# A change to a kernel

A Trainium2 kernel in raw Bass. Each change is traced through the code before it is run; then its result is given, and at the end why.

## The inputs

From the reference program:

~~~python
kernel_name = 'mk_flamingo_gated_d4_seqx_r8_73b3b2'
~~~

The reference program's inputs, by name, type and shape:

~~~text
x: float32 [8, 128, 512]
ctx_4096: float32 [8, 128, 512]
mask_Bx1x4096_ff1: float32 [8, 1, 512]
g_xattn: float32 [4]
g_ffn: float32 [4]
L0_xattn_Wq: float32 [64, 128]
L0_xattn_bq: float32 [64]
L0_xattn_Wk: float32 [64, 128]
L0_xattn_bk: float32 [64]
L0_xattn_Wv: float32 [64, 128]
L0_xattn_bv: float32 [64]
L0_xattn_Wo: float32 [128, 64]
L0_xattn_bo: float32 [128]
L0_ffn_w1: float32 [1376, 512]
L0_ffn_w2: float32 [1376, 512]
L0_ffn_w3: float32 [512, 1376]
L1_ffn_W_org: float32 [512, 512]
L1_ffn_lora_down: float32 [8, 512, 64]
L1_ffn_lora_up: float32 [8, 64, 512]
L1_ffn_lora_keys: float32 [8, 128]
L1_ffn_Wq: float32 [128, 512]
L2_xattn_Wq: float32 [1536, 512]
L2_xattn_Wk: float32 [384, 512]
L2_xattn_Wv: float32 [384, 512]
L2_xattn_Wo: float32 [512, 1536]
L2_ffn_W_base: float32 [512, 512]
L2_ffn_b_base: float32 [512]
L2_ffn_W_router: float32 [8, 512]
L2_ffn_A: float32 [8, 16, 512]
L2_ffn_B: float32 [8, 512, 16]
L3_xattn_wq: float32 [512, 512]
L3_xattn_wk: float32 [128, 512]
L3_xattn_wv: float32 [128, 512]
L3_xattn_wo: float32 [512, 512]
L3_xattn_ln_w: float32 [512]
L3_ffn_w_gate: float32 [1376, 512]
L3_ffn_w_up: float32 [1376, 512]
L3_ffn_w_down: float32 [512, 1376]
~~~

## The kernel

This version passes the check below. Parts that the changes do not touch are left out, as marked.

~~~python
from contextlib import ExitStack
import numpy as np
import concourse.bass as bass
from concourse import mybir
F32 = mybir.dt.float32
F16 = mybir.dt.float16
BF16 = mybir.dt.bfloat16
U32 = mybir.dt.uint32
ALU = mybir.AluOpType
ACT = mybir.ActivationFunctionType
AX = mybir.AxisListType
P = 128
NB = 8
D = 512
KT = D // P
EPS = 1e-5
def after(eng, sem, value):
    eng.wait_ge(sem, value)
    if not isinstance(value, int):
        eng.sem_inc(PASSED[str(eng.engine)], 1)
PASSED = {}
class Chip:
# ... lines 23 to 25 left out
        sb = self.sb
        self.x = sb("x_res", [P, NB, D])
        self.ctx_n = sb("ctx_nat", [P, NB, D])
        self.ctx_t = sb("ctx_tr", [P, KT, NB * P])
# ... lines 30 to 34 left out
        self.tanh_g = sb("tanh_g", [P, 8])
# ... lines 36 to 51 left out
    def sb(self, name, shape, dt=F32, ctx=None):
        return (ctx or self.ctx).enter_context(self.nc.sbuf_tensor(name, shape, dt))
    def sem(self, name, ctx=None):
        if ctx is None:
            return self.ctx.enter_context(self.nc.semaphore(name))
# ... lines 57 to 68 left out
    def x_at(self, b):
        return self.x[:, bass.ds(b, 1), :].rearrange("p a n -> p (a n)")
def row_stats(chip, dve, b, s_x, updates):
    after(dve, s_x, updates)
    chip.nc.vector.bn_stats(chip.ln_stats[:, bass.ds(b, 1), :], chip.x_at(b)).then_inc(chip.ln_sems["stats_ready"], 1)
def layernorm_all(chip, tag, transposed, loads=None, rms=False, prepare=None, scratch=None):
# ... lines 75 to 79 left out
    with ExitStack() as ctx:
        if transposed:
            hn = scratch if scratch is not None else chip.sb("ln_h" + tag, [P, 2, D], F32, ctx)
            ps = ctx.enter_context(nc.psum_tensor("ln_ps" + tag, [P, 2, D], F32))
# ... lines 84 to 170 left out
def load_inputs(chip):
    nc, a = chip.nc, chip.args
    with ExitStack() as ctx:
        ones = chip.sb("ones_f", [P, P], F32, ctx)
        with nc.Block() as block:
            @block.sync
            def _(sp):
# ... lines 178 to 180 left out
                sp.dma_start(chip.ctx_n[:, :, :], a["ctx"].rearrange("b p n -> p b n")).then_inc(chip.s_ctx, 16)
# ... lines 182 to 193 left out
            def _(act):
                act.wait_ge(chip.s_in, 16 * 3)
                nc.scalar.activation(chip.tanh_g[:], chip.gates[:], ACT.Tanh).then_inc(chip.s_tg, 1)
# ... lines 197 to 206 left out
def l0_attention(chip):
    nc, a = chip.nc, chip.args
    h_n = chip.hall[:, :].rearrange("p (b n) -> p b n", b=NB)
    with ExitStack() as ctx:
        sb = lambda n, s, d=F32: chip.sb("a0_" + n, s, d, ctx)
# ... lines 212 to 232 left out
        nmax = sb("neg_max", [P, P])
# ... lines 234 to 239 left out
        tmp = sb("tmp", [P, 2, D])
        s_w = sem("weights_landed")
        s_c = sem("consts_ready")
# ... lines 243 to 264 left out
        s_x = sem("x_updated")
# ... lines 266 to 270 left out
        with ExitStack() as pctx:
            ps = lambda n, s, d=F32: pctx.enter_context(nc.psum_tensor("a0_" + n, s, d))
# ... lines 273 to 277 left out
            with nc.Block() as block:
# ... lines 279 to 302 left out
                def _(pe):
# ... lines 304 to 306 left out
                    pe.sem_inc(s_raw, 2)
                    pe.sem_inc(s_qk, 2)
                    pe.sem_inc(s_or, 1)
                    pe.sem_inc(s_o, 1)
# ... lines 311 to 380 left out
                    def step(b, s, last=False):
                        n = b + 1
                        if not last:
                            proj(n, 0)
                            proj(n, 1)
                        scores_t(b, s, 0)
                        if not last:
                            proj(n, 2)
                        scores_t(b, s, 1)
                        pv(b, s, 0)
                        if not last:
                            proj(n, 3)
                        pv(b, s, 1)
                        scores_t(b, s, 2)
                        if not last:
                            v_proj(n)
                            scores(n, 1 - s, 0)
                        pv(b, s, 2)
                        pv(b, s, 3)
                        scores_t(b, s, 3)
                        if not last:
                            scores(n, 1 - s, 1)
                        pv(b, s, 4)
                        pv(b, s, 5)
                        if not last:
                            scores(n, 1 - s, 2)
                        pv(b, s, 6)
                        if not last:
                            scores(n, 1 - s, 3)
                        pv(b, s, 7)
                        if not last:
                            maxima_as_rows(n)
# ... lines 413 to 419 left out
                def _(act):
                    act.wait_ge(s_w, 16 * 7)
                    act.wait_ge(chip.s_ctx, 16 * (1 + KT))
                    def biased(b, g):
                        after(act, s_proj, b * 4 + (g + 1))
                        after(act, s_qk, b * 4 + (g + 1))
                        nc.scalar.activation(raw[:, g % 2, :], pproj[:, g % 2, :], ACT.Identity,
                                             bias=bqk[:, g:g + 1]).then_inc(s_raw, 1)
# ... lines 428 to 437 left out
                    def step(b, last=False):
                        if not last:
                            biased(b + 1, 0)
                            static_ctx(b + 1)
                            biased(b + 1, 1)
                        for k in range(H0):
                            exponentials(b, k)
                            if k in (1, 3) and not last:
                                biased(b + 1, 2 + k // 2)
                        after(act, s_pv, b * 8 + 8)
                        after(act, s_o, b + 1)
                        nc.scalar.copy(oraw[:, :], po[:, :]).then_inc(s_or, 1)
# ... lines 450 to 457 left out
                def _(dve):
# ... lines 459 to 462 left out
                    nc.vector.tensor_reduce(lo4, gv, AX.X, ALU.add).then_inc(s_c, 1)
# ... lines 464 to 469 left out
                    def second(b):
                        after(dve, s_or, b + 2)
                        nc.vector.reciprocal(rec[:, :], oraw[64:128, :]).then_inc(s_rec, 1)
# ... lines 473 to 475 left out
                    def first(b, s):
# ... lines 477 to 492 left out
                        for m in range(H0 // 2):
# ... lines 494 to 496 left out
                            nc.vector.tensor_reduce(to, psa[:, :, :].rearrange("p e (n j) -> p e n j", n=WN),
                                                    AX.X, ALU.max, negate=True).then_inc(s_max, 1)
# ... lines 499 to 508 left out
            with nc.Block() as block:
# ... lines 510 to 518 left out
                def _(pe):
                    pe.sem_inc(s_y, 2)
# ... lines 521 to 528 left out
                def _(dve):
                    dve.sem_inc(s_x, 2)
                    with dve.Fori(0, NB // 2) as pair:
                        for u in range(2):
# ... lines 533 to 538 left out
                            nc.vector.scalar_tensor_tensor(out=chip.x_at(b), in0=tmp[:, u, :],
                                                           scalar=chip.tanh_g[:, 0:1], in1=chip.x_at(b),
                                                           op0=ALU.mult, op1=ALU.add).then_inc(s_x, 1)
# ... lines 542 to 562 left out
def l0_ffn(chip):
# ... lines 564 to 576 left out
    with ExitStack() as ctx:
        sb = lambda n, s, d=F32: chip.sb("f0_" + n, s, d, ctx)
        sem = lambda n: chip.sem("f0_" + n, ctx)
        ps = lambda n, s, d=F32: ctx.enter_context(nc.psum_tensor("f0_" + n, s, d))
# ... lines 581 to 594 left out
        s_n = sem("normalized")
# ... lines 596 to 608 left out
        s_x = sem("x_updated")
# ... lines 610 to 627 left out
        with nc.Block() as block:
            @block.sync
            def _(sp):
                with sp.Fori(1, MT // 2) as i:
                    for u in range(2):
                        m = i * 2 + u
                        after(sp, s_sg, m * LEVELS - LEVELS)
                        sp.dma_start(wch[:, u, 0:D], w1[bass.ds(m * P, P), :]).then_inc(s_wl[u], 16)
                        sp.dma_start(wch[:, u, D:2 * D], w2[bass.ds(m * P, P), :]).then_inc(s_wl[u], 16)
                        sp.dma_start(wch[:, u, 2 * D:C], w3[:, bass.ds(m * D, D)]).then_inc(s_wl[u], 16)
# ... lines 638 to 643 left out
            def _(pe):
                pe.sem_inc(s_used, RING)
                pe.sem_inc(s_u, 2)
# ... lines 647 to 674 left out
                def step(m, u):
                    for k in range(LEVELS):
                        level(m + 1, k)
                        if k % 3 == 2:
                            gemm(m, u, k // 3)
                    for idx in (5, 6, 7):
                        gemm(m, u, idx)
                    transposed(m + 1, 0)
                    for idx in (8, 9, 10):
                        gemm(m, u, idx)
                    transposed(m + 1, 1)
                    for idx in range(11, 16):
                        gemm(m, u, idx)
# ... lines 688 to 702 left out
                step(0, 0)
                with pe.Fori(0, (MT - 3) // 2) as i:
                    for u in range(2):
                        step(i * 2 + (u + 1), 1 - u)
                step(MT - 2, 1)
# ... lines 708 to 712 left out
                for i in range(NB):
                    if i in (0, NB // 2):
                        pe.wait_ge(s_h, 2 * MT + 1 + i // (NB // 2))
                    if i >= 2:
                        pe.wait_ge(s_x, i - 1)
# ... lines 718 to 723 left out
            def _(act):
                act.sem_inc(s_sil, 2)
# ... lines 726 to 730 left out
                def w3_scaled(m, u):
                    after(act, s_used, m * LEVELS + (LEVELS + RING))
                    after(act, s_ams, m + 1)
                    for g in range((LAST3 if isinstance(m, int) and m == MT - 1 else D) // 64):
                        to = q3[:, bass.ds(m * D + 64 * g, 64)] if not isinstance(m, int) else \
# ... lines 736 to 746 left out
                def step(m, u):
                    silu(m, 0)
                    w3_scaled(m + 1, 1 - u)
                    stored(m + 1, 1 - u, 0)
                    stored(m + 1, 1 - u, 1)
                    silu(m, 1)
# ... lines 753 to 760 left out
                step(0, 0)
                with act.Fori(0, (MT - 3) // 2) as i:
                    for u in range(2):
                        step(i * 2 + (u + 1), 1 - u)
                step(MT - 2, 1)
# ... lines 766 to 771 left out
            def _(dve):
                dve.sem_inc(s_h, 2)
                def maxima(m, u, landed):
                    after(dve, s_wl[u], landed)
                    nc.vector.tensor_reduce(am[:, u, :], blocks(wch[:, u, :]), AX.X, ALU.max,
                                            apply_absolute_value=True).then_inc(s_am, 1)
                def normalized(m, u, first=False):
                    after(dve, s_am, m * 2 + 1)
                    nc.vector.tensor_scalar(rec[:, u, :], am[:, u, :], 1e-37, None, ALU.max).then_inc(s_am, 1)
                    after(dve, s_am, m * 2 + 2)
                    nc.vector.reciprocal(rec[:, u, :], rec[:, u, :]).then_inc(s_rec, 1)
                    if not first:
                        after(dve, s_q3, m - 1)
                    nc.vector.tensor_scalar(ams[:, u, :], am[:, u, :], CODE_UNIT, None, ALU.mult).then_inc(s_ams, 1)
                    after(dve, s_rec, m + 1)
                    nc.vector.tensor_tensor(blocks(wch[:, u, :]), blocks(wch[:, u, :]), per_block(rec[:, u, :], NBLK),
                                            ALU.mult).then_inc(s_n, 1)
# ... lines 789 to 802 left out
                def product(m, g):
# ... lines 804 to 806 left out
                    out = hid[0:r, m, g * D:(g + 1) * D] if isinstance(m, int) else \
                        hid[0:r, bass.ds(m, 1), g * D:(g + 1) * D].rearrange("p a n -> p (a n)")
                    nc.vector.tensor_tensor(out, pu[0:r, g, :], sil[0:r, g, :], ALU.mult).then_inc(s_h, 1)
                def step(m, u, landed, more=True):
                    sides(m + 1, 1 - u, range(0, 5))
                    if not (isinstance(m, int) and m == 0):
                        product(m - 1, 1)
                    sides(m + 1, 1 - u, range(5, LEVELS))
                    if more:
                        maxima(m + 2, u, landed)
                    scaled(m + 1, 1 - u)
                    if more:
                        normalized(m + 2, u)
                    product(m, 0)
                maxima(0, 0, 48)
                normalized(0, 0, first=True)
                sides(0, 0, range(LEVELS))
                maxima(1, 1, 48)
                scaled(0, 0, first=True)
                normalized(1, 1, first=True)
                step(0, 0, 96)
                with dve.Fori(0, (MT - 3) // 2) as i:
                    for u in range(2):
                        step(i * 2 + (u + 1), 1 - u, i * 48 + (96 + 48 * u))
                step(MT - 2, 1, None, more=False)
# ... lines 832 to 834 left out
                for b in range(NB):
                    dve.wait_ge(s_d, b + 1)
                    nc.vector.scalar_tensor_tensor(out=chip.x_at(b), in0=psum[:, b % 2, :], scalar=chip.tanh_g[:, 4:5],
                                                   in1=chip.x_at(b), op0=ALU.mult, op1=ALU.add).then_inc(s_x, 1)
                    row_stats(chip, dve, b, s_x, b + 1)
# ... lines 840 to 850 left out
def l2_attention_weights(chip):
    r = chip.regA
    q, kv = HEADS2 * HD2, KV2 * HD2
    o1 = KT * q
    o2, o3 = o1 + KT * kv, o1 + 2 * KT * kv
# ... lines 856 to 862 left out
    for k in range(KT):
        raw_k = a["l2_wk"][:, k, :].rearrange("p (r u d) -> p u r d", r=KV2, d=32)
        raw_q = a["l2_wq"][:, k, :].rearrange("p (r g u d) -> p u g r d", r=KV2, d=32, u=U2)
        for u in range(U2):
            loads.append((wk[:, k, u * P:(u + 1) * P].rearrange("p (r d) -> p r d", d=32), raw_k[:, u], landed))
            for g in range(HEADS2 // KV2):
                at = (u * (HEADS2 // KV2) + g) * P
                loads.append((wq[:, k, at:at + P].rearrange("p (r d) -> p r d", d=32), raw_q[:, u, g], landed))
    return loads + [(wv, a["l2_wv"], landed), (wo, a["l2_wo"], landed)]
U2 = HD2 // 32
L2_LOADS = KT * U2 * (1 + HEADS2 // KV2) + 2
H1, C1 = 8, 16
def l1_attention(chip):
    nc = chip.nc
    layernorm_all(chip, "a1", transposed=False, loads=l1_ffn_loads(chip))
    h_n = chip.hall[:, :].rearrange("p (b n) -> p b n", b=NB)
    KW = P + H1
    with ExitStack() as ctx:
# ... lines 881 to 892 stand in the diff
        drec = sb("den_rec", [P, 2, KT, H1])
        tmp = sb("tmp", [P, 2, D])
        s_c = sem("const_ready")
        s_k = sem("head_columns_ready")
        s_nmx = sem("neg_max_ready")
        s_ek = sem("exp_k_ready")
        s_eq = sem("exp_q_ready")
        s_tr = sem("k_transposed")
        s_kt = sem("k_t_ready")
        s_krec = sem("k_rec_ready")
        s_kvp = sem("kv_product_ready")
        s_kv = sem("kv_ready")
        s_out = sem("out_ready")
        s_dr = sem("den_rec_ready")
        s_t = sem("tmp_ready")
        s_y = sem("y_ready")
        s_x = sem("x_updated")
        with nc.Block() as block:
            @block.sync
            def _(sp):
                for dst, src, landed in l2_attention_loads(chip):
                    sp.dma_start(dst, src).then_inc(landed, 16)
            @block.gpsimd
            def _(pool):
                nc.gpsimd.memset(same[:], 1.0).then_inc(s_c, 1)
                v = same[:, :].rearrange("p (g e) -> p g e", g=H1)
                pool.wait_ge(s_c, 1)
                nc.gpsimd.affine_select(out=v, in_=v, compare_op=ALU.is_ge, fill=0.0, base=0,
                                        pattern=[[-C1, H1], [0, C1]], channel_multiplier=1).then_inc(s_c, 1)
                pool.wait_ge(s_c, 2)
                nc.gpsimd.affine_select(out=v, in_=v, compare_op=ALU.is_ge, fill=0.0, base=C1 - 1,
                                        pattern=[[C1, H1], [0, C1]], channel_multiplier=-1).then_inc(s_c, 1)
            @block.scalar
            def _(act):
                with act.Fori(0, NB // 2) as pair:
# ... lines 928 to 958 stand in the diff
                        after(pe, s_kv, b + 1)
                        for k in range(KT):
# ... lines 961 to 1001 stand in the diff
                        nc.vector.reciprocal(drec[:, u, :, :], pout[:, u, :, P:KW]).then_inc(s_dr, 1)
                        after(dve, s_dr, b + 1)
                        nc.vector.tensor_tensor(tmp[:, u, :].rearrange("p (k g e) -> p k g e", k=KT, g=H1),
# ... lines 1005 to 1020 stand in the diff
    layernorm_all(chip, "f1", transposed=True)
    h_t = chip.hall[:, :].rearrange("p (k t) -> p k t", k=KT)
    worg, down, up, wq, keys = l1_ffn_weights(chip)
    with ExitStack() as ctx:
        sb = lambda n, s, d=F32: chip.sb("f1_" + n, s, d, ctx)
        sem = lambda n: chip.sem("f1_" + n, ctx)
        ps = lambda n, s, d=F32: ctx.enter_context(nc.psum_tensor("f1_" + n, s, d))
        psc, phl, pout = ps("ps_score", [P, 2, D]), ps("ps_hl", [P, 2, D]), ps("ps_out", [P, 2, D])
        ones = sb("ones", [P, P])
        hs = sb("h_b", [P, 2, KT, P])
        hm = sb("h_sum", [P, 2, KT])
        qb = sb("q_bcast", [P, 2, P])
        nmx = sb("neg_max", [P, 2, 1])
        e8 = sb("exp", [P, 2, E1])
        es = sb("exp_sum", [P, 2, 1])
        er = sb("exp_rec", [P, 2, 1])
        cc = sb("coeff", [P, 2, KT])
        hl = sb("hl", [P, 2, KT, P])
        s_c = sem("const_ready")
# ... lines 1040 to 1051 left out
        s_x = sem("x_updated")
        with nc.Block() as block:
            @block.gpsimd
            def _(pool):
                nc.gpsimd.memset(ones[:], 1.0).then_inc(s_c, 1)
                with pool.Fori(0, NB // 2) as pair:
                    for u in range(2):
                        b = pair * 2 + u
                        after(pool, s_y, b + 1)
                        nc.gpsimd.tensor_copy(hs[:, u, :, :], h_t[:, :, bass.ds(b * P, P)]).then_inc(s_hs, 1)
            @block.tensor
            def _(pe):
                pe.wait_ge(chip.s_l1f, 16 * 5)
                pe.sem_inc(s_y, 2)
                with pe.Fori(0, NB // 2) as pair:
# ... lines 1067 to 1083 left out
                    for u in range(2):
                        b = pair * 2 + u
                        after(pe, s_x, b + 1)
                        for k in range(KT):
                            nc.tensor.matmul(pout[:, u, :], hs[:, u, k, :], worg[:, k, :], start=(k == 0), stop=False)
                        after(pe, s_hl, b + 1)
                        for t in range(KT):
                            mm = nc.tensor.matmul(pout[:, u, :], hl[:, u, t, :], up[:, t, :], start=False,
# ... lines 1092 to 1094 left out
            def _(act):
                with act.Fori(0, NB // 2) as pair:
                    for u in range(2):
                        b = pair * 2 + u
                        after(act, s_nmx, b + 1)
                        nc.scalar.activation(e8[:, u, :], psc[:, u, 0:E1], ACT.Exp, bias=nmx[:, u, :],
                                             accum_out=es[:, u, :]).then_inc(s_e, 1)
            @block.vector
            def _(dve):
                dve.sem_inc(s_x, 2)
                dve.wait_ge(s_c, 1)
                with dve.Fori(0, NB // 2) as pair:
                    for u in range(2):
                        b = pair * 2 + u
                        after(dve, s_hs, b + 1)
                        nc.vector.tensor_reduce(hm[:, u, :], hs[:, u, :, :], AX.X, ALU.add).then_inc(s_hm, 1)
# ... lines 1111 to 1116 left out
                    for u in range(2):
                        b = pair * 2 + u
                        after(dve, s_sc, b + 1)
                        nc.vector.tensor_reduce(nmx[:, u, :], psc[:, u, 0:E1], AX.X, ALU.max, negate=True)\
                          .then_inc(s_nmx, 1)
                    for u in range(2):
                        b = pair * 2 + u
                        after(dve, s_e, b + 1)
                        nc.vector.reciprocal(er[:, u, :], es[:, u, :]).then_inc(s_er, 1)
# ... lines 1126 to 1135 left out
                    for u in range(2):
                        b = pair * 2 + u
                        after(dve, s_y, b + 3)
                        nc.vector.scalar_tensor_tensor(out=chip.x_at(b), in0=pout[:, u, :], scalar=chip.tanh_g[:, 5:6],
                                                       in1=chip.x_at(b), op0=ALU.mult, op1=ALU.add).then_inc(s_x, 1)
                        row_stats(chip, dve, b, s_x, b + 3)
def l2_attention(chip):
# ... lines 1143 to 1148 left out
    U = HD2 // 32
    with ExitStack() as ctx:
        sb = lambda n, s, d=F32: chip.sb("a2_" + n, s, d, ctx)
# ... lines 1152 to 1157 left out
        kt = sb("k_t", [P, U, 2 * P])
# ... lines 1159 to 1161 left out
        nmax = sb("neg_max", [P, P])
# ... lines 1163 to 1168 left out
        s_c = sem("const_ready")
# ... lines 1170 to 1190 left out
        s_x = sem("x_updated")
# ... lines 1192 to 1197 left out
        ps = lambda n, s, d=F32: ctx.enter_context(nc.psum_tensor("a2_ps_" + n, s, d))
        pst, pb, po, py = ps("st", [P, KV2, D]), ps("b", [P, 2, D]), ps("o", [P, D]), ps("y", [P, D])
# ... lines 1200 to 1202 left out
        with nc.Block() as block:
            @block.tensor
            def _(pe):
                pe.wait_ge(chip.s_l2a, 16 * L2_LOADS)
                pe.wait_ge(s_c, 3)
                def queries(b, u, free=None):
                    if free:
                        after(pe, *free)
                    for g in range(G2):
                        for k in range(KT):
                            mm = nc.tensor.matmul(pb[:, u % 2, g * P:(g + 1) * P], wq_of(k, u, g),
                                                  h_t[:, k, bass.ds(b * P, P)], start=(k == 0), stop=(k == KT - 1))
                    mm.then_inc(s_qp, 1)
                def keys(b, u, free=None):
                    if free:
                        after(pe, *free)
                    for part, src in ((0, chip.ctx_t), (1, h_t)):
                        for k in range(KT):
                            mm = nc.tensor.matmul(pb[:, 1 - u % 2, part * P:(part + 1) * P], wk_of(k, u),
                                                  src[:, k, bass.ds(b * P, P)], start=(k == 0), stop=(k == KT - 1))
                    mm.then_inc(s_kp, 1)
                def values(b, part, free=None):
# ... lines 1225 to 1227 left out
                    for k in range(KT):
                        mm = nc.tensor.matmul(py[:, 0:KV2 * HD2], (cs, hs)[part][:, k, :], wv[:, k, :],
# ... lines 1230 to 1343 left out
            def _(act):
                def static_copies(b):
                    nc.scalar.copy(cs[:], chip.ctx_t[:, :, bass.ds(b * P, P)]).then_inc(s_cs, 1)
                    nc.scalar.copy(hs[:], h_t[:, :, bass.ds(b * P, P)]).then_inc(s_cs, 1)
# ... lines 1348 to 1350 left out
                def keys(b, u):
                    after(act, s_kp, b * 3 + (u + 1))
                    nc.scalar.copy(kt[:, u, :], pb[:, 1 - u % 2, 0:2 * P]).then_inc(s_kt, 1)
# ... lines 1354 to 1392 left out
            def _(dve):
# ... lines 1394 to 1397 left out
                def updated(b):
                    after(dve, s_y, b + 1)
                    nc.vector.scalar_tensor_tensor(out=chip.x_at(b), in0=py[:, :], scalar=chip.tanh_g[:, 2:3],
                                                   in1=chip.x_at(b), op0=ALU.mult, op1=ALU.add).then_inc(s_x, 1)
                    row_stats(chip, dve, b, s_x, b + 1)
# ... lines 1403 to 1405 left out
                def keys16(b, u):
                    after(dve, s_kt, b * 3 + (u + 1))
                    nc.vector.tensor_copy(k16[:, u, :], kt[:, u, :]).then_inc(s_16, 1)
                def values(b, part):
                    after(dve, s_vp, b * 2 + (part + 1))
                    nc.vector.tensor_copy(v[:, part, :, 0:HD2],
                                          py[:, 0:KV2 * HD2].rearrange("p (g e) -> p g e", g=KV2)).then_inc(s_v, 1)
                def maxima(b, pair):
                    after(dve, s_sa, b * 2 + (pair + 1))
                    for half in range(2):
                        to = nmax[:, :].rearrange("p (r x) -> p r x", r=KV2)[:, 2 * half:2 * half + 2,
                                                                             2 * pair:2 * pair + 2]
                        nc.vector.tensor_reduce(to, pst[:, 2 * half:2 * half + 2, :]
                                                .rearrange("p r (e s) -> p r e s", e=2), AX.X, ALU.max, negate=True)\
                          .then_inc(s_max, 1)
# ... lines 1421 to 1426 left out
                def normalized(b, r):
                    after(dve, s_pv, b * 4 + (r + 1))
                    og = po[:, 0:G2 * (HD2 + 1)].rearrange("p (g e) -> p g e", g=G2)
                    nc.vector.reciprocal(rec[:, r % 2, :], og[:, :, HD2]).then_inc(s_rec, 1)
                    after(dve, s_rec, b * 4 + (r + 1))
                    nc.vector.tensor_tensor(o[:, r * G2 * HD2:(r + 1) * G2 * HD2].rearrange("p (g e) -> p g e", g=G2),
                                            og[:, :, 0:HD2], rec[:, r % 2, :].rearrange("p (g a) -> p g a", a=1)
                                            .broadcast_to([P, G2, HD2]), ALU.mult).then_inc(s_o, 1)
# ... lines 1435 to 1473 left out
def l2_ffn(chip):
# ... lines 1475 to 1477 left out
    wra, wbase, wb, bias = l2_ffn_weights(chip)
    with ExitStack() as ctx:
        sb = lambda n, s, d=F32: chip.sb("f2_" + n, s, d, ctx)
        sem = lambda n: chip.sem("f2_" + n, ctx)
        ps = lambda n, s, d=F32: ctx.enter_context(nc.psum_tensor("f2_ps_" + n, s, d))
        pr, ptr, pout = ps("ra", [P, 2, D]), ps("tr", [P, 2, D]), ps("out", [P, 2, D])
# ... lines 1484 to 1488 left out
        nmx = sb("neg_max", [P, 2, 1])
# ... lines 1490 to 1499 left out
        s_c = sem("const_ready")
# ... lines 1501 to 1506 left out
        s_tr = sem("weighted_transposed")
        s_hwt = sem("weighted_t_ready")
        s_y = sem("y_ready")
        s_x = sem("x_updated")
        with nc.Block() as block:
            @block.gpsimd
            def _(pool):
# ... lines 1514 to 1516 left out
                with pool.Fori(0, NB // 2) as pair:
                    for u in range(2):
                        b = pair * 2 + u
                        after(pool, s_y, b + 1)
                        nc.gpsimd.tensor_copy(hs[:, u, :, :], h_t[:, :, bass.ds(b * P, P)]).then_inc(s_hs, 1)
                l3_queries_laid_out(chip, pool)
            @block.tensor
            def _(pe):
                pe.wait_ge(chip.s_l2f, 16 * 4)
                pe.wait_ge(s_c, 3)
                pe.sem_inc(s_y, 2)
                with pe.Fori(0, NB // 2) as pair:
# ... lines 1529 to 1535 left out
                    for u in range(2):
# ... lines 1537 to 1542 left out
                        nc.tensor.transpose(ptr[:, u, 0:P], hw[:, u, :], chip.ident[:]).then_inc(s_tr, 1)
                        after(pe, s_hwt, b + 1)
                        nc.tensor.matmul(pout[:, u, :], hwt[:, u, :], wb, start=False, stop=True).then_inc(s_y, 1)
            @block.scalar
            def _(act):
                with act.Fori(0, NB // 2) as pair:
                    for u in range(2):
                        b = pair * 2 + u
                        after(act, s_nmx, b + 1)
                        nc.scalar.activation(e8[:, u, :], pr[:, u, 0:E2], ACT.Exp, bias=nmx[:, u, :]).then_inc(s_e, 1)
                    for u in range(2):
                        b = pair * 2 + u
                        after(act, s_tr, b + 1)
                        nc.scalar.copy(hwt[:, u, :], ptr[:, u, 0:P]).then_inc(s_hwt, 1)
            @block.vector
            def _(dve):
                dve.sem_inc(s_x, 2)
# ... lines 1560 to 1563 left out
                with dve.Fori(0, NB // 2) as pair:
# ... lines 1565 to 1569 left out
                    for u in range(2):
# ... lines 1571 to 1578 left out
                        nc.vector.reciprocal(tr[:, u, :], ts[:, u, :]).then_inc(s_ch, 1)
# ... lines 1580 to 1594 left out
                    for u in range(2):
                        b = pair * 2 + u
                        after(dve, s_y, b + 3)
                        nc.vector.scalar_tensor_tensor(out=chip.x_at(b), in0=pout[:, u, :], scalar=chip.tanh_g[:, 6:7],
                                                       in1=chip.x_at(b), op0=ALU.mult, op1=ALU.add).then_inc(s_x, 1)
# ... lines 1600 to 1701 left out
def l3_attention(chip):
# ... lines 1703 to 1710 left out
    with ExitStack() as ctx:
        sb = lambda n, s, d=F32: chip.sb("a3_" + n, s, d, ctx)
# ... lines 1713 to 1724 left out
        nmax = sb("neg_max", [P, P])
# ... lines 1726 to 1741 left out
        s_tr = sem("weights_transposed")
        s_ws = sem("weights_stored")
        s_wm = sem("w_down_middle_stored")
        s_c = sem("const_ready")
        s_k = sem("masks_ready")
# ... lines 1747 to 1764 left out
        s_x = sem("x_updated")
# ... lines 1766 to 1773 left out
        ps = lambda n, s, d=F32: ctx.enter_context(nc.psum_tensor("a3_ps_" + n, s, d))
        pa, pst = ps("a", [P, 2, D]), ps("st", [P, 2, D])
        po, pden = ps("o", [P, D]), ps("den", [P, D])
        pm, py = ps("mix", [P, D]), ps("y", [P, D])
        pk, pv_, pn = pm[:, 0:2 * P], pm[:, 2 * P:3 * P], pm[:, 3 * P:4 * P]
        with nc.Block() as block:
            @block.sync
            def _(sp):
                gu, down = chip.args["l3_wgu"], chip.args["l3_wd"]
                with sp.Fori(0, NB) as j:
                    for p, (at, r) in enumerate(GU):
                        after(sp, s_q, j * 4 + (p + 1))
                        sp.dma_start(raw[p][0:r, :], gu[bass.ds(j * STEP_ROWS + at, r), :]).then_inc(s_wl[p], 16)
                    after(sp, s_q, j * 4 + 4)
                    for half in range(2):
                        sp.dma_start(raw[3][WDR * half:WDR * half + WDR, :],
                                     down[bass.ds(j * WDR, WDR), WDO * half:WDO * half + WDC]).then_inc(s_wl[3], 16)
            @block.tensor
            def _(pe):
                pe.wait_ge(s_c, 5)
                pe.sem_inc(s_tr, 4)
                pe.wait_ge(s_k, 5)
                pe.sem_inc(s_pv, 1)
                pe.sem_inc(s_kv, 1)
# ... lines 1798 to 1869 left out
                def weights_transposed(j, f):
# ... lines 1871 to 1889 left out
                    mm.then_inc(s_tr, 1)
                def step(b, s, before=True, last=False):
                    n = b + 1
                    scores_t(b, s, 0)
                    if not last:
                        queries(n, range(0, 4))
                    scores_t(b, s, 1)
                    if not last:
                        queries(n, range(4, 8))
                    scores_t(b, s, 2)
                    if not last:
                        keys_and_values(n)
                    scores_t(b, s, 3)
                    if before:
                        weights_transposed(b - 1, 0)
                    scores_t(b, s, 4)
                    if before:
                        weights_transposed(b - 1, 1)
                    if not last:
                        scores(n, 1 - s, 0)
                    scores_t(b, s, 5)
                    if before:
                        weights_transposed(b - 1, 2)
                    if not last:
                        scores(n, 1 - s, 1)
                    scores_t(b, s, 6)
                    if before:
                        weights_transposed(b - 1, 3)
                    scores_t(b, s, 7)
                    if not last:
                        scores(n, 1 - s, 2)
                    if before:
                        output(b - 1)
                    weighted_values(b, s, 0)
                    weighted_values(b, s, 1)
                    if not last:
                        scores(n, 1 - s, 3)
                        maxima_as_rows(n)
# ... lines 1928 to 1938 left out
                pe.wait_ge(s_x, NB + 1)
# ... lines 1940 to 1942 left out
            def _(act):
                def context(b):
                    after(act, s_kv, b + 1)
                    nc.scalar.copy(cs[:], chip.ctx_t[:, :, bass.ds(b * P, P)]).then_inc(s_cs, 1)
# ... lines 1947 to 1975 left out
                def step(b, s, before=True, last=False):
                    if not last:
                        context(b + 1)
                    exponentials(b, 0)
                    exponentials(b, 1)
                    if not last:
                        queries(b + 1, 1 - s)
                    exponentials(b, 2)
                    if not last:
                        keys(b + 1)
                    exponentials(b, 3)
                    if before:
                        weights_stored(b - 1, 0)
                    exponentials(b, 4)
                    if before:
                        weights_stored(b - 1, 1)
                    exponentials(b, 5)
                    if before:
                        weights_stored(b - 1, 2)
                    exponentials(b, 6)
                    if before:
                        weights_stored(b - 1, 3)
                    exponentials(b, 7)
# ... lines 1999 to 2010 left out
            def _(dve):
                dve.sem_inc(s_o, 1)
                dve.sem_inc(s_k4, 1)
                dve.sem_inc(s_x, 1)
                id_ = chip.ident[:, :]
                nc.vector.tensor_reduce(head4[:], id_.rearrange("p (b i) -> p i b", i=QG), AX.X, ALU.add)\
                  .then_inc(s_k, 1)
                for c in range(NC):
                    nc.vector.tensor_reduce(sel2c[:, c:c + 1],
                                            id_.rearrange("p (r c i) -> p c r i", r=RG, c=8)[:, c], AX.XY, ALU.add)\
                      .then_inc(s_k, 1)
                nc.vector.tensor_reduce(lowk[:, 0:1], id_.rearrange("p (r h y) -> p h r y", r=RG, h=2)[:, 1], AX.XY,
                                        ALU.add, negate=True).then_inc(s_k, 1)
                dve.wait_ge(s_k, 4)
                nc.vector.tensor_copy(sel2[:, :, :], sel2c[:, :].rearrange("p (c a) -> p c a", a=1)
                                      .broadcast_to([P, NC, P])).then_inc(s_k, 1)
                def updated(b):
                    after(dve, s_y, b + 1)
                    nc.vector.scalar_tensor_tensor(out=chip.x_at(b), in0=py[:, :], scalar=chip.tanh_g[:, 3:4],
                                                   in1=chip.x_at(b), op0=ALU.mult, op1=ALU.add).then_inc(s_x, 1)
                    row_stats(chip, dve, b, s_x, b + 2)
# ... lines 2032 to 2054 left out
                def maxima(b, unit):
                    c, pair = unit // 2, unit % 2
                    after(dve, s_sa, b * 4 + (unit + 1))
                    to = nmax[:, :].rearrange("p (r x) -> p r x", r=RG)[:, 2 * pair:2 * pair + 2, QG * c:QG * c + QG]
                    nc.vector.tensor_reduce(to, pa[:, :, :].rearrange("p e (i j) -> p e i j", i=QG), AX.X, ALU.max,
                                            negate=True).then_inc(s_max, 1)
# ... lines 2061 to 2071 left out
                def step(b, s, before=True):
                    j, n = b, b + 1
                    rounding(j, 0, 0)
                    rounding(j, 0, 1)
                    rounding(j, 0, 2)
                    front(n, 1 - s)
                    rounding(j, 0, 3)
                    rounding(j, 1, 0)
                    maxima(n, 0)
                    rounding(j, 1, 1)
                    rounding(j, 1, 2)
                    maxima(n, 1)
                    rounding(j, 1, 3)
                    rounding(j, 2, 0)
                    maxima(n, 2)
                    rounding(j, 2, 1)
                    rounding(j, 2, 2)
                    if before:
                        updated(b - 1)
                    maxima(n, 3)
                    rounding(j, 2, 3)
                    maxima_spread(n)
                    back(b)
                    for part in range(4):
                        rounding(j, 3, part)
# ... lines 2097 to 2113 left out
def l3_ffn(chip):
# ... lines 2115 to 2119 left out
    with ExitStack() as ctx:
        sb = lambda n, s, d=F32: chip.sb("f3_" + n, s, d, ctx)
        sem = lambda n: chip.sem("f3_" + n, ctx)
        ps = lambda n, s, d=F32: ctx.enter_context(nc.psum_tensor("f3_ps_" + n, s, d))
# ... lines 2124 to 2132 left out
        ptr = ps("tr", [P, 2, 2 * D], BF16)
# ... lines 2134 to 2145 left out
        s_x = sem("x_updated")
        with nc.Block() as block:
# ... lines 2148 to 2234 left out
            def _(dve):
# ... lines 2236 to 2247 left out
                def updated(b):
                    after(dve, s_y, b + 1)
                    nc.vector.scalar_tensor_tensor(out=chip.x_at(b), in0=pd[:, :], scalar=chip.tanh_g[:, 7:8],
                                                   in1=chip.x_at(b), op0=ALU.mult, op1=ALU.add).then_inc(s_x, 1)
# ... lines 2252 to 2285 left out
        chip = Chip(nc, ctx, args, out)
# ... lines 2287 to 2340 left out
~~~

## The check

Each version is built for the chip and then run in the instruction-level simulator with its race detector on. The run must end, and the outputs must be finite and agree with the reference within bounds. A version can fail by a data race, a semaphore race, a deadlock, NaN or inf, wrong values, a read of memory that it has not written, or a refusal by the build. The simulator fills memory that was never written with NaN and refuses most reads of bytes that still belong to an earlier tile.

## Change 1, to the kernel above

~~~diff
--- before.py
+++ after.py
@@ -881,12 +881,13 @@
         sb = lambda n, s, d=F32: chip.sb("a1_" + n, s, d, ctx)
         sem = lambda n: chip.sem("a1_" + n, ctx)
         ps = lambda n, s, d=F32: ctx.enter_context(nc.psum_tensor("a1_" + n, s, d))
-        ptr, pkv, pout = ps("ps_tr", [P, 2, D]), ps("ps_kv", [P, 2, D]), ps("ps_out", [P, 2, KT, D // 2])
+        ptr, pout = ps("ps_tr", [P, 2, D]), ps("ps_out", [P, 2, KT, D // 2])
+        pkv, py = ps("ps_kv", [P, 4, P]), ps("ps_y", [P, D])
         same = sb("same_head", [P, P])
-        nmx = sb("neg_max", [P, 2, 1])
+        nmx = sb("neg_max", [P, NB])
         ek = sb("exp_k", [P, 2, D])
-        ksum = sb("k_sum", [P, 2, 1])
-        krec = sb("k_rec", [P, 2, 1])
+        ksum = sb("k_sum", [P, NB])
+        krec = sb("k_rec", [P, NB])
         eq = sb("exp_q", [P, 2, D])
         kt = sb("k_t", [P, 2, KT, P])
         kv = sb("kv", [P, 2, KW])
@@ -928,31 +929,36 @@
                     for u in range(2):
                         b = pair * 2 + u
                         after(act, s_nmx, b + 1)
+                        after(act, s_tr, b + 1)
+                        nc.scalar.activation(ek[:, u, :], chip.ctx_n[:, bass.ds(b, 1), :].rearrange("p a n -> p (a n)"),
+                                             ACT.Exp, bias=nmx[:, bass.ds(b, 1)], accum_out=ksum[:, bass.ds(b, 1)])\
+                          .then_inc(s_ek, 1)
+                    for u in range(2):
+                        b = pair * 2 + u
                         after(act, s_out, b + 1)
-                        nc.scalar.activation(ek[:, u, :], chip.ctx_n[:, bass.ds(b, 1), :].rearrange("p a n -> p (a n)"),
-                                             ACT.Exp, bias=nmx[:, u, :], accum_out=ksum[:, u, :]).then_inc(s_ek, 1)
                         nc.scalar.activation(eq[:, u, :], h_n[:, bass.ds(b, 1), :].rearrange("p a n -> p (a n)"),
                                              ACT.Exp).then_inc(s_eq, 1)
             @block.tensor
             def _(pe):
                 pe.wait_ge(s_c, 3)
+                pe.sem_inc(s_tr, 2)
                 pe.sem_inc(s_out, 2)
-                with pe.Fori(0, NB // 2) as pair:
-                    for u in range(2):
-                        b = pair * 2 + u
-                        after(pe, s_ek, b + 1)
-                        after(pe, s_x, b + 1)
+                def keys_transposed(pair):
+                    for u in range(2):
+                        after(pe, s_ek, pair * 2 + (u + 1))
                         for k in range(KT):
                             mm = nc.tensor.transpose(ptr[:, u, k * P:(k + 1) * P], ek[:, u, k * P:(k + 1) * P],
                                                      chip.ident[:])
                         mm.then_inc(s_tr, 1)
+                def key_values(pair):
                     for u in range(2):
                         b = pair * 2 + u
                         after(pe, s_kt, b + 1)
                         for k in range(KT):
-                            mm = nc.tensor.matmul(pkv[:, u, 0:P], kt[:, u, k, :], chip.ctx_t[:, k, bass.ds(b * P, P)],
+                            mm = nc.tensor.matmul(pkv[:, u, :], kt[:, u, k, :], chip.ctx_t[:, k, bass.ds(b * P, P)],
                                                   start=(k == 0), stop=(k == KT - 1))
                         mm.then_inc(s_kvp, 1)
+                def outputs(pair):
                     for u in range(2):
                         b = pair * 2 + u
                         after(pe, s_eq, b + 1)
@@ -961,41 +967,47 @@
                             mm = nc.tensor.matmul(pout[:, u, k, 0:KW], eq[:, u, k * P:(k + 1) * P], kv[:, u, :],
                                                   start=True, stop=True)
                         mm.then_inc(s_out, 1)
+                def transposed_back(pair):
                     for u in range(2):
                         b = pair * 2 + u
                         after(pe, s_t, b + 1)
+                        after(pe, s_x, b + 1)
                         for k in range(KT):
-                            mm = nc.tensor.transpose(ptr[:, u, k * P:(k + 1) * P], tmp[:, u, k * P:(k + 1) * P],
+                            mm = nc.tensor.transpose(py[:, k * P:(k + 1) * P], tmp[:, u, k * P:(k + 1) * P],
                                                      chip.ident[:])
                         mm.then_inc(s_y, 1)
+                keys_transposed(0)
+                with pe.Fori(0, NB // 2 - 1) as pair:
+                    key_values(pair)
+                    keys_transposed(pair + 1)
+                    outputs(pair)
+                    transposed_back(pair)
+                key_values(NB // 2 - 1)
+                outputs(NB // 2 - 1)
+                transposed_back(NB // 2 - 1)
             @block.vector
             def _(dve):
-                dve.sem_inc(s_x, 2)
-                dve.wait_ge(s_c, 3)
-                for u in range(2):
-                    nc.vector.tensor_copy(kv[:, u, P:KW], same[:, :].rearrange("p (g e) -> p g e", g=H1)[:, :, 0])\
-                      .then_inc(s_k, 1)
-                dve.wait_ge(s_k, 2)
+                dve.sem_inc(s_x, 1)
                 def maxima(pair):
                     for u in range(2):
-                        nc.vector.tensor_reduce(nmx[:, u, :], chip.ctx_n[:, bass.ds(pair * 2 + u, 1), :], AX.X, ALU.max,
+                        b = pair * 2 + u
+                        nc.vector.tensor_reduce(nmx[:, bass.ds(b, 1)], chip.ctx_n[:, bass.ds(b, 1), :], AX.X, ALU.max,
                                                 negate=True).then_inc(s_nmx, 1)
-                def attend(pair, more=True):
-                    for u in range(2):
-                        b = pair * 2 + u
-                        after(dve, s_tr, b + 1)
+                def keys_stored(pair):
+                    for u in range(2):
+                        after(dve, s_tr, pair * 2 + (u + 3))
                         nc.vector.tensor_copy(kt[:, u, :, :], ptr[:, u, :].rearrange("p (k c) -> p k c", k=KT))\
                           .then_inc(s_kt, 1)
+                def key_values(pair):
                     for u in range(2):
                         b = pair * 2 + u
                         after(dve, s_ek, b + 1)
-                        nc.vector.reciprocal(krec[:, u, :], ksum[:, u, :]).then_inc(s_krec, 1)
+                        nc.vector.reciprocal(krec[:, bass.ds(b, 1)], ksum[:, bass.ds(b, 1)]).then_inc(s_krec, 1)
                         after(dve, s_krec, b + 1)
                         after(dve, s_kvp, b + 1)
-                        nc.vector.scalar_tensor_tensor(out=kv[:, u, 0:P], in0=pkv[:, u, 0:P], scalar=krec[:, u, :],
+                        nc.vector.scalar_tensor_tensor(out=kv[:, u, 0:P], in0=pkv[:, u, :], scalar=krec[:, bass.ds(b, 1)],
                                                        in1=same[:, :], op0=ALU.mult, op1=ALU.mult).then_inc(s_kv, 1)
-                    if more:
-                        maxima(pair + 1)
+                def normalized(pair):
                     for u in range(2):
                         b = pair * 2 + u
                         after(dve, s_out, b + 3)
@@ -1005,16 +1017,33 @@
                                                 pout[:, u, :, 0:P].rearrange("p k (g e) -> p k g e", g=H1),
                                                 drec[:, u, :, :].rearrange("p k (g a) -> p k g a", a=1)
                                                 .broadcast_to([P, KT, H1, C1]), ALU.mult).then_inc(s_t, 1)
+                def updated(pair):
                     for u in range(2):
                         b = pair * 2 + u
                         after(dve, s_y, b + 1)
-                        nc.vector.scalar_tensor_tensor(out=chip.x_at(b), in0=ptr[:, u, :], scalar=chip.tanh_g[:, 1:2],
+                        nc.vector.scalar_tensor_tensor(out=chip.x_at(b), in0=py[:, :], scalar=chip.tanh_g[:, 1:2],
                                                        in1=chip.x_at(b), op0=ALU.mult, op1=ALU.add).then_inc(s_x, 1)
-                        row_stats(chip, dve, b, s_x, b + 3)
+                        row_stats(chip, dve, b, s_x, b + 2)
+                def step(pair, further, more=True):
+                    key_values(pair)
+                    if further:
+                        maxima(pair + 2)
+                    if more:
+                        keys_stored(pair + 1)
+                    normalized(pair)
+                    updated(pair)
                 maxima(0)
-                with dve.Fori(0, NB // 2 - 1) as pair:
-                    attend(pair)
-                attend(NB // 2 - 1, more=False)
+                maxima(1)
+                dve.wait_ge(s_c, 3)
+                for u in range(2):
+                    nc.vector.tensor_copy(kv[:, u, P:KW], same[:, :].rearrange("p (g e) -> p g e", g=H1)[:, :, 0])\
+                      .then_inc(s_k, 1)
+                dve.wait_ge(s_k, 2)
+                keys_stored(0)
+                with dve.Fori(0, NB // 2 - 2) as pair:
+                    step(pair, further=True)
+                step(NB // 2 - 2, further=False)
+                step(NB // 2 - 1, further=False, more=False)
 E1, R1 = 8, 64
 def l1_ffn(chip):
     nc = chip.nc
~~~

### Trace

1. The diff, hunk by hunk.
 - Allocation: `ptr` stays [P,2,D]. `pout` stays [P,2,KT,256]. `pkv` shrinks from [P,2,D] to [P,4,P], and `py` [P,D] is new. `nmx`, `ksum` and `krec` become [P,NB].
 - ACT: the `ek` loop now runs ahead of the `eq` loop, and a wait on `s_tr` is added.
 - PE: `s_tr` is pre-raised by 2. The body is split into `keys_transposed`, `key_values`, `outputs` and `transposed_back`, with the next pair's keys transposed early. The `s_x` wait moves to the transposes into `py`.
 - DVE: `s_x` is pre-raised by 1 instead of 2. `keys_stored` and `updated` are split off, maxima run two pairs ahead, and `row_stats` waits for b+2.

2. PSUM space. `ptr` takes 2·512·4 = 4096 B per partition, 2 banks. `pout` takes 2·4·256·4 = 8192 B, 4 banks. `pkv` takes 4·128·4 = 2048 B, 1 bank. `py` takes 2048 B, 1 bank. The sum is 8 banks, exactly the capacity. The SBUF growth is 3·(8−2)·4 = 72 B per partition, negligible.

3. Maxima counts. `maxima(0)` and `maxima(1)` give `s_nmx` = 4. The loop `Fori(0, 2)` adds `maxima(2)` and `maxima(3)`, reaching 8. ACT waits for b+1 up to 8. Each b owns its column `bass.ds(b, 1)`, so running ahead overwrites no bias still in use. The same holds for `ksum` and `krec`, each written before its read: `s_ek` covers `ksum`, `s_krec` covers `krec`.

4. Can ACT overwrite `ek` too early? For b=0 and 1 the wait is 1 and 2, met by `pe.sem_inc(s_tr, 2)`. For b=2 it is 3, which needs the transposes of b=0. For b=7 it is 8, the transposes of b=5. Slot u is free each time. DVE `keys_stored(0)` waits for 3 and 4, the first two real transposes; `keys_stored(3)` waits for 9 and 10. The offset of 2 is right.

5. `ptr` reuse. `keys_transposed(pair + 1)` has no wait of its own on the copy to `kt`, but PE runs `key_values(pair)` first, with `after(pe, s_kt, b + 1)` for both slots. For pair 0 that is `s_kt` 1 and 2, so both banks of `ptr` have been read. The back transposes no longer use `ptr`.

6. `kt` and `kv` reuse. `keys_stored(1)` follows DVE `key_values(0)`, whose `s_kvp` waits for 1 and 2 show that both slots' matmuls are finished. `kv` is rewritten in step 1 after `normalized(0)` waited for `s_out` 3 and 4, thus after `outputs(0)` read it. The `P:KW` columns are filled after `dve.wait_ge(s_c, 3)` and closed by `dve.wait_ge(s_k, 2)`.

7. `pout`, `tmp`, `eq`. `outputs(1)` comes after `transposed_back(0)`, which waited for `s_t` 1 and 2, so `pout` was read. `tmp` is rewritten after `updated(0)` waited for `s_y` 1 and 2. `eq` for b=2 waits for `s_out` 3, outputs of b=0 with the pre-raise of 2.

8. `py` has one slot. `s_x` starts at 1. The transposes for b=0 pass at 1; those for b=1 need 2, raised only by the update of b=0. `row_stats(..., b + 2)` for b=0 also waits for 2, the update itself. At b=7 the values are 8 for PE and 9 for the statistics. PE and DVE alternate on that bank in order.

9. Is there a cycle? PE `keys_transposed(1)` needs `s_ek` 3 and 4. ACT gives them after `s_nmx` 4 (from the early maxima), `s_tr` 4 and `eq` of pair 0, whose `s_out` 1 and 2 are pre-raised. `keys_transposed(2)` needs `s_ek` 5 and 6, hence `s_nmx` 6 from `maxima(2)` in DVE step 0, and `s_out` 3 and 4 from `outputs(0)`, earlier on PE. DVE `keys_stored(1)` needs only `s_tr` 5 and 6, issued before `outputs(0)`. In the tail, PE pair 3 and `step(3, more=False)` match. No cycle appears.

10. `pkv` within one pair. Slot u starts at byte u·512, so slots 0 and 1 lie in the same 2 KiB bank, on all four quadrants. Formerly `pkv[:, u, 0:P]` had a stride of D, 2048 B, one bank per slot. PE does four matmuls for u=0, then `mm.then_inc(s_kvp, 1)`, then `after(pe, s_kt, b + 1)` for u=1 and four more matmuls into `pkv[:, 1, :]`. DVE waits for `s_kvp` b+1 with u=0 and runs `scalar_tensor_tensor(... in0=pkv[:, u, :] ...)` on slot 0.

11. Does anything hold PE's slot 1 back until that read is over? Its only wait is `s_kt` = 2 for b=1, and DVE raised that in `keys_stored(0)`, before it entered `key_values(0)`. `s_kv` is waited for only in `outputs`, after both slots. Does anything hold DVE's slot 0 read until slot 1 is written? It waits for `s_ek` 1, `s_krec` 1 and `s_kvp` 1, never 2. So the TensorE write of slot 1 and the VectorE read of slot 0 are unordered. The increment at `s_kvp` 1 even releases DVE just as PE starts slot 1. Pair 1 (`s_kvp` 3 against slot 1 of b=3), pair 2 and pair 3 repeat it.

12. The Trainium skill's PSUM page states that a TensorE write and a VectorE read of one bank and quadrant at once raise a collision, even at disjoint columns, and asks for guarding by bank and not by address. The bytes differ, and the start flag of slot 1 clears only written-bits of a finished slot 0, so the sums themselves stay right.

13. The pair-to-pair reuse of `pkv` is ordered: PE passes `s_kv` 1 and 2 in `outputs(0)` before `key_values(1)`. The slots of `ptr` and of `pout` (two banks each) do not share banks.

14. Weighing. Counts, slot reuse, space and progress close. The remaining fault is step 11: two engines in one PSUM bank without an order, met in the first pair. The uncertainty is whether the detector judges this overlap by bank or by bytes; bank conflicts are named among the data races. The forecast is a data race on the `pkv` bank.

Verdict before the run: it fails with a data race (chance of passing: 19 in 100).

### Result

The version failed with a data race.

~~~text
PsumBankConflict: PSUM bank conflict (core 0): DVE READ(a1_ps_kv) and the earlier PE WRITE(a1_ps_kv) both use PSUM bank 6, partitions 0-31, and nothing orders them: the earlier instruction is PE instruction #2363 and engine DVE is only synchronized with PE instructions through #2359.
Prior Instruction I-3838 :  PE Matmult out=[dt.float32@a1_ps_kv_set+128:[[512, 128], [1, 128]]] in=[dt.float32@ctx_tr_set:R[PE_tmp_3836][[4096, 128], [1, 128]], dt.float32@a1_k_t_set+896:[[1024, 128], [1, 128]]] start_tensor_calc=False stop_tensor_calc=True tile_size=(128, 128) tile_position=(0, 0)  update:S[a1_kv_product_ready]++1
Current Instruction I-3964 : DVE TensorScalarPtr out=[dt.float32@a1_kv_set:[[272, 128], [1, 128]]] in=[dt.float32@a1_ps_kv_set:[[512, 128], [1, 128]], dt.float32@a1_k_rec_set:R[DVE_tmp_3958][[8, 128], [1, 1]], dt.float32@a1_same_head_set:[[128, 128], [1, 128]]] op0=AluOpType.mult reverse0=False op1=AluOpType.mult reverse1=False apply_transpose=False is_tensor_scalar_addr=False is_scalar_tensor_tensor=True is_tensor_tensor_scan=False negate_second_output=False  update:S[a1_kv_ready]++1
~~~

## Trying a fix

Steps 10 and 11 found it: the DVE READ is the slot 0 read, the PE WRITE at `a1_ps_kv_set+128` ends slot 1. `s_kvp` b + 1 syncs DVE only through #2359, not #2363. The read must wait until both slots of bank 6 are written.

~~~diff
--- before.py
+++ after.py
@@ -1005,5 +1005,5 @@
                         nc.vector.reciprocal(krec[:, bass.ds(b, 1)], ksum[:, bass.ds(b, 1)]).then_inc(s_krec, 1)
                         after(dve, s_krec, b + 1)
-                        after(dve, s_kvp, b + 1)
+                        after(dve, s_kvp, pair * 2 + 2)
                         nc.vector.scalar_tensor_tensor(out=kv[:, u, 0:P], in0=pkv[:, u, :], scalar=krec[:, bass.ds(b, 1)],
                                                        in1=same[:, :], op0=ALU.mult, op1=ALU.mult).then_inc(s_kv, 1)
~~~

Both reads of a pair now follow its second `s_kvp`, and PE returns to `pkv` only after `s_kv` in `outputs`, so bank 6 is ordered both ways. PE reaches that count with `s_kt` alone, already raised by `keys_stored`, so no cycle arises; the last pair waits for 8, the final count. No space is added. The remaining risk is a second fault that the first one hid in the reordered pairs. Chance of passing: 88 in 100.

The patched version passed the check.

The pass confirms that the added order removes the reported conflict and lets the run end with agreeing outputs; the patched version was not run on a chip. The patch cures the fault. It gives up the overlap of DVE's slot 0 product with PE's slot 1 matmuls, while the packed `pkv` and the early `keys_transposed` stay. A PE wait for `s_kv` before slot 1 would be another place to mend.

## Why change 1 failed

The rule is that two engines must be ordered per PSUM bank and quadrant, not per byte; it comes from the message and the Trainium skill's PSUM page. Before the change a full bank per slot protected these lines, so a count for one slot was enough. A chip is exposed too: the skill page gives PSUM_COLLISION (status 1004) and mostly wrong data for a colliding reader.

The trace in hindsight. The forecast of a data race on the `pkv` bank was right, and steps 10 and 11 decided it. Recounted, the bank sum of 8, the `s_tr` offset of 2, the `s_out` and `s_x` values and the 72 bytes of growth all hold. Step 14 left open whether the detector judges by bank or by bytes; the message settles that for the bank, since the bytes of the two slots are disjoint. That step also says that bank conflicts are named among the data races; the check as printed does not name them, and it is the result that counts this one as a data race. The pass of the patched version agrees with step 9's finding of no cycle and with the other orderings in the simulator.

To carry over. When a PSUM tensor is repacked so that two slots share a bank and a quadrant, check that any two accesses to it by different engines are ordered, in either direction (here the VectorE read of one slot and TensorE's writes to the other), because a per-slot semaphore count that was enough with one bank per slot may no longer be.
